# A change to a kernel

A Trainium2 kernel in raw Bass. Each change is traced through the code before it is run; then its result is given, and at the end why.

## The inputs

From the reference program:

~~~python
kernel_name = 'mk_lm_tower_d2_tok_ids1024_r4_f5b028'
~~~

The reference program's inputs, by name, type and shape:

~~~text
x: int32 [4, 512]
L0_tok_weight: float32 [50257, 256]
L0_attn_W_qkva: float32 [768, 256]
L0_attn_gamma: float32 [256]
L0_ffn_q_node_w: float32 [15, 256]
L0_ffn_q_node_b: float32 [15]
L0_ffn_q_w1: float32 [16, 256, 64]
L0_ffn_q_b1: float32 [16, 64]
L0_ffn_q_w2: float32 [16, 64, 256]
L0_ffn_q_b2: float32 [16, 256]
L0_ffn_k_node_w: float32 [15, 256]
L0_ffn_k_node_b: float32 [15]
L0_ffn_k_w1: float32 [16, 256, 64]
L0_ffn_k_b1: float32 [16, 64]
L0_ffn_k_w2: float32 [16, 64, 256]
L0_ffn_k_b2: float32 [16, 256]
L0_ffn_v_node_w: float32 [15, 256]
L0_ffn_v_node_b: float32 [15]
L0_ffn_v_w1: float32 [16, 256, 64]
L0_ffn_v_b1: float32 [16, 64]
L0_ffn_v_w2: float32 [16, 64, 256]
L0_ffn_v_b2: float32 [16, 256]
L1_attn_adaptive_scale: float32 [16]
L1_attn_Wq: float32 [1024, 256]
L1_attn_bq: float32 [1024]
L1_attn_Wk: float32 [1024, 256]
L1_attn_bk: float32 [1024]
L1_attn_Wv: float32 [1024, 256]
L1_attn_bv: float32 [1024]
L1_attn_Wo: float32 [256, 1024]
L1_attn_bo: float32 [256]
L1_attn_gamma: float32 [256]
L1_attn_beta: float32 [256]
L1_ffn_w_gate: float32 [704, 256]
L1_ffn_w_up: float32 [704, 256]
L1_ffn_w_down: float32 [256, 704]
~~~

## The kernel

This version passes the check below. Parts that the changes do not touch are left out, as marked.

~~~python
from contextlib import ExitStack
import concourse.bass as bass
from concourse import mybir
F32 = mybir.dt.float32
F32R = mybir.dt.float32r
U32 = mybir.dt.uint32
I32 = mybir.dt.int32
ALU = mybir.AluOpType
ACT = mybir.ActivationFunctionType
AX = mybir.AxisListType
P = 128
NSEQ, SEQ, D = 4, 512, 256
NBLK = SEQ // P
KD = D // P
SPLIT = 2
E1 = 3 * D
LEAVES, LEAFW, DEPTH = 16, 64, 4
# ... lines 18 to 20 left out
TREE = 32
RT = 3 * TREE
NNODE = 48
FAR = 2.0 ** 120
HEADS, HDIM = 16, 64
PAIRS = HEADS // 2
QUARTERS = 4
UNITS = HEADS * NBLK
FF = 704
FPB = 16
# ... lines 31 to 39 stand in the diff
NCH3 = 8 * 1024 // CH
LN_EPS = 1e-5
class Banks:
    def __init__(self, filled, emptied):
        self.filled_sem, self.emptied_sem = filled, emptied
        self.before = [0] * 8
    def layer(self, order, times=NSEQ):
        if hasattr(self, "place"):
            self.before = [n + self.times * k for n, k in zip(self.before, self.per)]
        self.times = times
        self.place, self.per = {}, [0] * 8
        for what, bank in order:
            assert what not in self.place
            self.place[what] = (bank, self.per[bank])
            self.per[bank] += 1
        return BankLayer(self, dict(self.place), list(self.per), list(self.before))
class BankLayer:
    def __init__(self, banks, place, per, before):
        self.banks, self.place, self.per, self.before = banks, place, per, before
    def count(self, what, b, more):
        bank, n = self.place[what]
        return b * self.per[bank] + (self.before[bank] + n + more)
    def room(self, what, b):
        return self.banks.emptied_sem[self.place[what][0]], self.count(what, b, 1)
    def filled(self, what, b):
        return self.banks.filled_sem[self.place[what][0]], self.count(what, b, 1)
    def emptied(self, what, b):
        return self.banks.emptied_sem[self.place[what][0]], self.count(what, b, 2)
    def fill(self, what):
        return self.banks.filled_sem[self.place[what][0]]
    def empty(self, what):
        return self.banks.emptied_sem[self.place[what][0]]
class Steps:
    def __init__(self, sem):
        self.sem, self.base = sem, 0
    def start(self, b, per):
        self.b, self.per, self.n = b, per, 0
# ... lines 77 to 79 left out
    def link(self, eng, ins):
        self.n += 1
        ins.then_inc(self.sem, 1)
        eng.wait_ge(self.sem, self.b * self.per + (self.base + self.n))
# ... lines 84 to 109 left out
        piece = [("norm", u - norm)] if norm <= u < norm + 11 else []
# ... lines 111 to 118 left out
def build(nc, ids, table, w1qkva, gamma1, node_w, node_b, w2raw, route, b1, b2, w3raw, bq, bk, bv,
          ascale_row, ascale_part, bo, gamma3, beta3, w_gate, w_up, w_down, ident_in, out):
    with ExitStack() as ctx:
        def region(name, cols, dt):
            return ctx.enter_context(nc.sbuf_tensor(name, [P, cols], dt))
        def sem(name):
            return ctx.enter_context(nc.semaphore(name))
        opnd = region("operands", 41472, F32R)
        data = region("data", 10240, F32)
        small = region("small", 600, F32)
        idx = region("token_ids", NSEQ * NBLK, I32)
        def cut(tensor, at, *shape):
            n = 1
            for s in shape:
                n *= s
            ap = tensor[:, at:at + n]
            names = "abcd"[:len(shape)]
            if len(shape) == 1:
                return ap
            return ap.rearrange(f"p ({' '.join(names)}) -> p {' '.join(names)}",
                                **{c: s for c, s in zip(names[1:], shape[1:])})
        def f32(ap):
            return ap.bitcast(F32)
        h = cut(data, 0, NSEQ * NBLK, D)
        xn = cut(data, 4096, NBLK, D)
        A0 = 5120
        raw = cut(data, A0 + 2048, 3, CH)
        gate = cut(data, A0, KD, SEQ)
# ... lines 147 to 149 left out
        xT = cut(opnd, 24576, SPLIT, KD, SEQ)
# ... lines 151 to 168 left out
        p3 = cut(data, A0, 2, SEQ)
        pn3 = cut(data, A0 + 1024, 2, SEQ)
        att = cut(data, A0 + 2048, SEQ)
        att_lo = cut(data, A0 + 2560, SEQ)
        rawl = cut(data, A0, 4, CH)
        xnext = cut(data, A0 + 3840, NBLK, D)
        h_after = cut(data, 0, NSEQ * NBLK + NBLK, D)
        rows3 = cut(data, A0 + 3072, 3, D)
        wgu = cut(opnd, 0, SPLIT, KD, 2 * FF)
# ... lines 178 to 190 stand in the diff
        var_e = small[:, 160:164]
        rstd = small[:, 164:168]
        sdev = small[:, 168:172]
        coef = small[:, 172:176]
        neg_half = small[:, 176:180]
        pos_half = small[:, 180:184]
        gam1 = small[:, 184:186]
# ... lines 198 to 210 left out
        bank = [ctx.enter_context(nc.psum_tensor(f"bank{k}", [P, 512], F32)) for k in range(8)]
        banks = Banks([sem(f"bank_filled{k}") for k in range(8)], [sem(f"bank_emptied{k}") for k in range(8)])
# ... lines 213 to 216 left out
        order = [(("xT", k), k) for k in range(KD)] + [("node", 2), ("selT", 3), ("takT", 4)]
# ... lines 218 to 224 left out
        L3first = banks.layer([(s, {"xT": 4, "Q": 5, "K": 2, "V": 3, "S": 0}[s[0]] + (s[-1] if s[0] in ("xT", "V", "S") else 0))
                               for s in FIRST3], 1)
        order = []
        for s in PE_STEPS3:
            if s[0] == "PV":
                if s[1] % 2 == 0:
                    order.append((("PV", s[1] // 2), 4))
            elif s[0] == "O":
                if s[1] == PAIRS - 1:
                    order.append((("O", s[2]), 6 + s[2]))
# ... lines 235 to 245 stand in the diff
        w1_in = sem("w1_in")
        route_in = sem("route_in")
        route_lo_moved = sem("route_lo_moved")
        raw_in = [sem(f"raw_in{s}") for s in range(4)]
        raw_hi = sem("raw_hi")
        raw_lo = sem("raw_lo")
# ... lines 252 to 254 left out
        var_ready = sem("var_ready")
        rstd_ready = sem("rstd_ready")
# ... lines 257 to 271 left out
        pn_ready = sem("pn_ready")
        att_shift = sem("att_shift")
        att_ready = sem("att_ready")
        att_hi = sem("att_hi")
        at_ready = sem("at_ready")
        w3_prepared_q = sem("w3_prepared_q")
# ... lines 278 to 312 stand in the diff
                m = 0 if kind == "gate" else FF
                return [([(q[:, (n - n0) * D + k * P:(n - n0) * D + (k + 1) * P], (n - n0) * P, P)
                          for n in range(n0, n1)],
                         [(P, 0, (n1 - n0) * P, lambda s, k=k: wgu[:, s, k, m + n0 * P:m + n1 * P])])
                        for k in range(KD)]
            if kind == "tails":
                return [([(q[:, k * P:(k + 1) * P], 0, P)],
                         [(P, m * FTAIL, FTAIL, lambda s, k=k, m=m: wgu[:, s, k, m * FF + 5 * P:(m + 1) * FF])
                          for m in range(2)]) for k in range(KD)]
            cols = slice(part * P, (part + 1) * P)
            return [([(q[:, c * P:c * P + (P if c < FK - 1 else FTAIL)], c % 3 * P, P if c < FK - 1 else FTAIL)
                      for c in range(3 * t, 3 * t + 3)],
                     [(P, c % 3 * P, P, lambda s, c=c: wdn[:, s, c, cols]) if c < FK - 1 else
                      (FTAIL, c % 3 * P, P, lambda s, c=c: wdn[0:FTAIL, s, c, cols])
                      for c in range(3 * t, 3 * t + 3)]) for t in range(2)]
        def w2_flat(part):
# ... lines 329 to 334 stand in the diff
            for rows, c0, c1 in ((P, 0, 3),) if t == 0 else ((P, 3, 5), (FTAIL, 5, 6)):
                yield (hqT[0:rows, part, c0:c1, :],
                       bank[6 + t][0:rows, (c0 - 3 * t) * P:(c1 - 3 * t) * P].rearrange("p (c q) -> p c q", q=P))
        def tree_out(act, f, b):
            for o in range(KD if f < 2 else NBLK):
                act.wait_ge(*L2.filled(("tree", f, o), b))
                if f < 2:
                    act.activation((qT, kT)[f][:, 0, o, :], bank[o][:, :], ACT.Copy,
                                   scale=D ** -0.5 if f == 0 else 1.0).then_inc(tree_hi, 1)
# ... lines 344 to 346 left out
        def _(sp):
            sp.dma_start(idx[:, :], ids).then_inc(ids_in, 16)
            sp.dma_start(raw.rearrange("p a b -> p (a b)"), w1qkva).then_inc(w1_in, 16)
            sp.wait_ge(setup_done, 3)
            for dst, src in ((ident, ident_in), (gam1, gamma1), (nodew[:, :, 0:3 * NODES], node_w),
# ... lines 352 to 354 left out
                sp.dma_start(dst, src).then_inc(consts_in, 16)
            for f in range(3):
                rows = TREE * f
                sp.dma_start(scan.rearrange("p a b -> p (a b)")[0:RT, :], route[f]).then_inc(route_in, 16)
                sp.wait_ge(route_in, 16 * (3 * f + 1))
# ... lines 360 to 362 left out
                sp.wait_ge(route_split, f + 1)
                row = TREE * f + LEAVES + 1
                sp.dma_start(f32(route_w[row:row + 1, f, :]), f32(route_lo[row:row + 1, :])).then_inc(route_lo_moved, 16)
                sp.wait_ge(route_lo_moved, 16 * (f + 1))
            sp.dma_start(cut(data, A0, 3, D)[0:RT], b2).then_inc(consts_in, 16)
            sp.wait_ge(w1_ready, 2)
            with sp.Fori(0, NSEQ) as b:
                for k in range(6):
                    sp.wait_ge(raw_lo, b * 6 + k + 1)
                    sp.dma_start(raw[:, k % 3, :], w2raw[:, bass.ds(b * (6 * CH) + k * CH, CH)]
                                 ).then_inc(raw_in[k % 3], 16)
            for k in range(NCH3):
                if k < 4:
                    sp.wait_ge(*L2.emptied(("PV", 3), NSEQ - 1))
                    if k == 0:
                        sp.wait_ge(*L2.emptied(("PV", 2), NSEQ - 1))
                else:
                    sp.wait_ge(w3_prepared, k - 4 + 1)
# ... lines 381 to 395 stand in the diff
        @block.gpsimd
        def _(pool):
            pool.memset(neg_half, -0.5).then_inc(setup_done, 1)
            pool.memset(pos_half, 0.5).then_inc(setup_done, 1)
            pool.wait_ge(ids_in, 16)
            pool.wait_ge(setup_done, 3)
            def root(b, dst, src, exponent):
                return pool.tensor_tensor(dst, src, exponent, ALU.pow)
# ... lines 404 to 407 left out
            with pool.Fori(0, NSEQ) as b:
                pool.wait_ge(var_ready, b + 1)
                root(b, sdev, mv[:, :, 1], pos_half)
                root(b, rstd, var_e, neg_half).then_inc(rstd_ready, 1)
                for k in range(6):
                    pool.wait_ge(raw_hi, b * 6 + k + 1)
                    at = bass.ds(b * 6 * CH + k * CH, CH)
                    pool.tensor_tensor(w2_flat(1)[:, at], raw[:, k % 3, :], f32(w2_flat(0)[:, at]),
                                       ALU.subtract).then_inc(raw_lo, 1)
            with pool.Fori(0, NSEQ) as b:
                pool.wait_ge(var_ready, b + (NSEQ + 1))
                root(b, rstd, var_e, neg_half).then_inc(rstd_ready, 1)
            pool.wait_ge(var_ready, 2 * NSEQ + 1)
            root(0, rstd, var_e, neg_half).then_inc(rstd_ready, 1)
            def weights(u, b):
                pool.wait_ge(rinv_ready, b * UNITS + (u + 1))
                if u >= 2:
                    pool.wait_ge(*L3.filled(("T", u - 2), b))
                pool.sem_inc(pool_step, 1)
                pool.tensor_scalar(pn3[:, u % 2, :], p3[:, u % 2, :], rinv[:, u % 4:u % 4 + 1], 1.0,
                                   ALU.mult, ALU.mult).then_inc(pn_ready, 1)
            weights(0, 0)
            weights(1, 0)
            with pool.Fori(0, NSEQ) as b:
                for s_ in POOL_STEPS3:
                    if s_[0] == "S":
                        weights(s_[1], b)
                    elif s_[0] == "root":
                        pool.wait_ge(var_ready, b * 2 + (2 * NSEQ + 2))
                        root(b, rstd, var_e, neg_half).then_inc(rstd_ready, 1)
                    elif s_[1] < NBLK:
                        pool.tensor_tensor(xn[:, s_[1], :], xnext[:, s_[1], :], rows3[:, 0, :], ALU.add)
                    else:
                        hb = h[:, bass.ds(b * NBLK + (s_[1] - NBLK), 1), :].rearrange("p a d -> p (a d)")
# ... lines 442 to 450 stand in the diff
                pe.matmul(dst, stat(0), mov(0), start=start, stop=False, **kw)
                pe.matmul(dst, stat(0), mov(1), start=False, stop=False, **kw)
                return pe.matmul(dst, stat(1), mov(0), start=False, stop=stop, **kw)
            def turn_x(L, b, ready, base, per=NBLK):
                for k in range(KD):
                    pe.wait_ge(*L.room(("xT", k), b))
                for i in range(NBLK):
                    if i % (NBLK // per) == 0:
                        pe.wait_ge(ready, b * per + (base + i // (NBLK // per) + 1))
                    for k in range(KD):
                        mm = pe.transpose(bank[L.place[("xT", k)][0]][:, i * P:(i + 1) * P],
                                          xn[:, i, k * P:(k + 1) * P], ident)
                        if i == NBLK - 1:
                            mm.then_inc(L.fill(("xT", k)), 1)
            pe.wait_ge(consts_in, 16 * 10)
            pe.wait_ge(w1_ready, 2)
            with pe.Fori(0, NSEQ) as b:
                turn_x(L1, b, xn_ready, 0)
                for k in range(KD):
                    pe.wait_ge(*L1.emptied(("xT", k), b))
                for c in range(KD):
                    for what, e in (("a", 2 * KD + c), ("kv", KD + c), ("q", c)):
                        pe.wait_ge(*L1.room((what, c), b))
                        dst = bank[L1.place[(what, c)][0]]
                        for k in range(KD):
                            mm = product(dst[:, :], lambda s: w1[:, s, k, e * P:(e + 1) * P],
# ... lines 477 to 480 left out
                for c in range(KD):
                    pe.wait_ge(*L1.emptied(("q", c), b))
                    for i in range(NBLK):
                        mm = pe.transpose(bank[i // 2][:, i % 2 * D + c * P:i % 2 * D + (c + 1) * P],
# ... lines 485 to 584 left out
            def step3(s_, L, b, first):
# ... lines 586 to 627 left out
                elif what == "T":
# ... lines 629 to 631 left out
                    for kb in range(NBLK):
                        mm = pe.transpose(bank[2 + u % 2][:, kb * P:(kb + 1) * P],
                                          pn3[:, u % 2, kb * P:(kb + 1) * P], ident)
                    mm.then_inc(L.fill(s_), 1)
                elif what == "PV":
# ... lines 637 to 642 left out
                    pe.wait_ge(*L.emptied(("T", 2 * s_[1] + 1), b))
                    for kb in range(NBLK):
                        for s in range(SPLIT):
                            mm = pe.matmul(bank[4][:, half * D:(half + 1) * D],
                                           vs[:, head // 4 % 2, kb, head % 4, :], pT3[:, half, s, kb, :],
                                           start=(kb == 0 and s == 0), stop=(kb == NBLK - 1 and s == 1))
                    if half == 1:
                        mm.then_inc(L.fill(("PV", head)), 1)
                elif what == "O":
                    _, pair, t = s_
                    if pair == 0:
                        pe.wait_ge(*L.room(("O", t), b))
                    pe.wait_ge(at_ready, b * PAIRS + pair + 1)
                    for i in (2 * t, 2 * t + 1):
                        mm = product(bank[6 + i // 2][:, i % 2 * D:(i % 2 + 1) * D],
# ... lines 658 to 660 left out
                        if pair == PAIRS - 1 and i % 2:
                            mm.then_inc(L.fill(("O", i // 2)), 1)
            for s_ in FIRST3:
                step3(s_, L3first, 0, True)
            with pe.Fori(0, NSEQ) as b:
                for s_ in PE_STEPS3:
# ... lines 667 to 674 stand in the diff
                        mm = pe.transpose(bank[n_banks % 2][0:rows, at:at + P], src, ident)
# ... lines 676 to 703 stand in the diff
                    for t in range(2):
                        pe.wait_ge(*L4.emptied(("hT", i, t), b))
                    for c in range(FK):
                        rows = P if c < FK - 1 else FTAIL
# ... lines 708 to 717 stand in the diff
        def _(act):
            def x_hi_part(L, b, base, k, scale=None):
                act.wait_ge(*L.filled(("xT", k), b))
                src = bank[L.place[("xT", k)][0]][:, :]
                if scale is None:
                    ins = act.activation(xT[:, 0, k, :], src, ACT.Copy)
                else:
                    ins = act.activation(xT[:, 0, k, :], src, ACT.Identity, scale=scale[:, k:k + 1])
                ins.then_inc(xhi_ready, 1)
            def x_hi(L, b, base, scale=None):
                for k in range(KD):
                    x_hi_part(L, b, base, k, scale)
# ... lines 730 to 733 left out
            with act.Fori(0, NSEQ) as b:
                x_hi(L1, b, 0, gam1)
                for c in range(KD):
                    act.wait_ge(*L1.filled(("a", c), b))
                    act.activation(gate[:, c, :], bank[L1.place[("a", c)][0]][:, :], ACT.Sigmoid
                                   ).then_inc(L1.empty(("a", c)), 1)
# ... lines 740 to 768 left out
            def hi3(s_, L, b, first):
# ... lines 770 to 777 left out
                elif what == "V":
                    _, quarter, t = s_
# ... lines 780 to 796 left out
                elif what == "PV":
                    head = s_[1] // 2
                    act.wait_ge(*L.filled(("PV", head), b))
                    act.activation(att_lo[0:HDIM, :], bank[4][HDIM:P, :], ACT.Identity,
                                   bias=bvs[HDIM:P, head:head + 1]).then_inc(att_shift, 1)
                elif what == "pair":
                        head = 2 * s_[1] + 1
                        act.wait_ge(*L.emptied(("PV", head), b))
# ... lines 805 to 810 left out
                act.activation(w3_flat(0)[:, k * CH:(k + 1) * CH], rawl[:, k % 4, :], ACT.Copy
                               ).then_inc(w3_hi, 1)
            for s_ in FIRST3:
                hi3(s_, L3first, 0, True)
            with act.Fori(0, NSEQ) as b:
                for s_ in ACT_STEPS3:
# ... lines 817 to 848 stand in the diff
                            ins = act.activation(dst, src, ACT.Copy)
                        ins.then_inc(hT_hi, 1)
        @block.vector
        def _(dve):
            steps = Steps(dve_step)
            def link(ins):
                steps.link(dve, ins)
            for k in range(8):
                dve.sem_inc(banks.emptied_sem[k], 1)
            dve.sem_inc(raw_lo, 3)
            def moments(src):
                for i in range(NBLK):
                    ins = dve.bn_stats(stats[:, i, :], src(i))
                link(ins)
                dve.memset(var_e, 0.0)
                for i in range(NBLK):
                    ins = dve.bn_aggr(mv[:, i, :], stats[:, i, :])
                link(ins)
                dve.tensor_scalar(var_e, mv[:, :, 1], LN_EPS, None, ALU.add).then_inc(var_ready, 1)
            def h_at(b, i, n=1):
                ap = h[:, bass.ds(b * NBLK + i, n), :]
                return ap.rearrange("p a d -> p (a d)")
            def normalize(b, mult, done):
                for i in range(NBLK):
                    dve.tensor_scalar(xn[:, i, :], h_at(b, i), mv[:, i, 0:1], mult[:, i:i + 1],
                                      ALU.subtract, ALU.mult).then_inc(done, 1)
            def x_lo_part(L, b, base, k, scale=None):
                dve.wait_ge(*L.filled(("xT", k), b))
                dve.wait_ge(xhi_ready, b * KD + (base + k + 1))
                src = bank[L.place[("xT", k)][0]][:, :]
                if scale is None:
                    ins = dve.tensor_tensor(xT[:, 1, k, :], src, f32(xT[:, 0, k, :]), ALU.subtract)
                else:
                    ins = dve.scalar_tensor_tensor(xT[:, 1, k, :], src, scale[:, k:k + 1],
                                                   f32(xT[:, 0, k, :]), ALU.mult, ALU.subtract)
                ins.then_inc(L.empty(("xT", k)), 1)
            def x_lo(L, b, base, scale=None):
                for k in range(KD):
                    x_lo_part(L, b, base, k, scale)
# ... lines 888 to 1050 left out
            def lo3(s_, L, b, first):
# ... lines 1052 to 1102 left out
                elif what == "PV":
# ... lines 1104 to 1106 left out
                    rows = slice(head % 2 * HDIM, (head % 2 + 1) * HDIM)
# ... lines 1108 to 1118 left out
            for i in range(NBLK):
                dve.tensor_scalar(xnext[:, i, :], h[:, i, :], mv[:, i, 0:1], rstd[:, i:i + 1],
                                  ALU.subtract, ALU.mult).then_inc(xn_ready, 1)
            for s_ in FIRST3 + [("recip", 0), ("recip", 1)]:
                lo3(s_, L3first, 0, True)
            with dve.Fori(0, NSEQ) as b:
# ... lines 1125 to 1127 left out
                for t in range(2):
                    dve.wait_ge(*L3.filled(("O", t), b))
                    x2 = xn[:, 2 * t:2 * t + 2, :].rearrange("p a d -> p (a d)")
                    dve.tensor_tensor(x2, bank[6 + t][:, :], x2, ALU.add).then_inc(L3.empty(("O", t)), 1)
                for t in range(2):
                    dve.wait_ge(*L3.emptied(("O", t), b))
                moments(lambda i: xn[:, i, :])
                for i in range(NBLK):
                    ins = dve.scalar_tensor_tensor(xn[:, i, :], xn[:, i, :], mv[:, i, 0:1], rows3[:, 1, :],
                                                   ALU.subtract, ALU.mult)
                link(ins)
                dve.wait_ge(rstd_ready, b * 2 + (2 * NSEQ + 3))
                for i in range(NBLK):
                    ins = dve.scalar_tensor_tensor(h_at(b, i), xn[:, i, :], rstd[:, i:i + 1], h_at(b, i),
                                                   ALU.mult, ALU.add)
# ... lines 1143 to 1223 stand in the diff
           L0_ffn_k_w2, L0_ffn_k_b2, L0_ffn_v_node_w, L0_ffn_v_node_b, L0_ffn_v_w1, L0_ffn_v_b1, L0_ffn_v_w2,
           L0_ffn_v_b2, L1_attn_adaptive_scale, L1_attn_Wq, L1_attn_bq, L1_attn_Wk, L1_attn_bk, L1_attn_Wv,
           L1_attn_bv, L1_attn_Wo, L1_attn_bo, L1_attn_gamma, L1_attn_beta, L1_ffn_w_gate, L1_ffn_w_up,
           L1_ffn_w_down):
    import numpy as np
    import concourse.bacc as bacc
# ... lines 1230 to 1249 left out
    scale = np.asarray(L1_attn_adaptive_scale)
# ... lines 1251 to 1285 left out
~~~

## The check

Each version is built for the chip and then run in the instruction-level simulator with its race detector on. The run must end, and the outputs must be finite and agree with the reference within bounds. A version can fail by a data race, a semaphore race, a deadlock, NaN or inf, wrong values, a read of memory that it has not written, or a refusal by the build. The simulator fills memory that was never written with NaN and refuses most reads of bytes that still belong to an earlier tile.

## Change 1, to the kernel above

~~~diff
--- before.py
+++ after.py
@@ -31,9 +31,8 @@
 NFB = FF // FPB
 FK = (FF + P - 1) // P
 FTAIL = FF - (FK - 1) * P
-GRID_HALF = 0.75 * 2.0 ** 23
-GRID_ONE = 1.5 * 2.0 ** 23
-GRID_TWO = 3.0 * 2.0 ** 23
+EXPONENT = 0x7F800000
+ROUND = 1.5 * 2.0 ** 22
 BELOW = 1.0 - 2.0 ** -23
 CH = 512
 NCH2 = 3 * 4 * 1024 // CH
@@ -178,13 +177,13 @@
         wdn = cut(opnd, 5632, SPLIT, FK, D)
         hqT = cut(opnd, 8704, SPLIT, FK, P)
         FW = 768
+        w4first = region("first_weights", 2 * D, F32)
         q_x = data[:, A0:A0 + FW]
-        q_a = data[:, A0 + FW:A0 + 2 * FW]
-        q_b = data[:, A0 + 2 * FW:A0 + 3 * FW]
-        q_c = cut(data, A0 + 3 * FW, 2, FW)
-        silu = data[:, A0 + 5 * FW:A0 + 5 * FW + FF]
-        q_max = data[:, A0 + 4544:A0 + 4544 + FW // FPB]
-        q_inv = data[:, A0 + 4592:A0 + 4592 + FW // FPB]
+        silu = data[:, A0 + FW:A0 + 2 * FW]
+        q_a = cut(data, A0 + 2 * FW, 2, FW)
+        q_m = cut(data, A0 + 4 * FW, 2, FW)
+        q_scale = cut(data, A0 + 6 * FW, 2, FW // FPB)
+        q_inv = data[:, A0 + 6 * FW + 96:A0 + 6 * FW + 96 + FW // FPB]
         ident = small[:, 0:128]
         stats = cut(small, 128, NBLK, 6)
         mv = cut(small, 152, NBLK, 2)
@@ -235,11 +234,18 @@
             else:
                 order.append((s, {"S": s[1] % 2, "T": 2 + s[1] % 2}.get(s[0], 5)))
         L3 = banks.layer(order)
-        order = [(("xT", k), k) for k in range(KD)]
+        def gate_up_fills(i):
+            return [((what, i, t), 2 + 2 * m + t) for m, what in enumerate(("gate", "up")) for t in range(2)]
+        turn_fills = [(("xT", k), 6 + k) for k in range(KD)]
+        L4first = banks.layer(turn_fills + gate_up_fills(0), 1)
+        order = []
         for i in range(NBLK):
-            order += [(("gate", i, t), 2 + t) for t in range(2)] + [(("up", i, t), 4 + t) for t in range(2)]
+            order += gate_up_fills(i + 1) if i < NBLK - 1 else turn_fills + gate_up_fills(NBLK)
             order += [(("hT", i, t), 6 + t) for t in range(2)] + [(("down", i), i % 2)]
         L4 = banks.layer(order)
+        def up0_emptied(b):
+            sem_, n = L4.room(("up", 1, 1), b)
+            return sem_, n
         ids_in = sem("ids_in")
         consts_in = sem("consts_in")
         rows_gathered = sem("rows_gathered")
@@ -278,35 +284,41 @@
         w3_hi = sem("w3_hi")
         coef_ready = sem("coef_ready")
         h3_done = sem("h3_done")
-        w4_in = sem("w4_in")
-        w4_abs = sem("w4_abs")
-        w4_quantized = sem("w4_quantized")
+        w4_in = [sem(f"w4_in{s}") for s in range(3)]
+        divided = sem("divided")
+        rounded = sem("rounded")
+        quantized = sem("quantized")
         w4_turned = sem("w4_turned")
         w4_hi = sem("w4_hi")
         w4_split = sem("w4_split")
-        to_abs = sem("to_abs")
-        abs_ready = sem("abs_ready")
-        xq_ready = sem("xq_ready")
-        hq_ready = sem("hq_ready")
         hT_hi = sem("hT_hi")
         stored = sem("stored")
         block = ctx.enter_context(nc.Block())
         out_rows = out.rearrange("b (i p) d -> p (b i) d", p=P)
-        W4_JOBS = [("gate", (0, 3)), ("gate", (3, 5)), ("up", (0, 3)), ("up", (3, 5)), ("tails", None),
+        W4_JOBS = [("gate", (3, 5)), ("gate", (0, 3)), ("up", (0, 3)), ("up", (3, 5)), ("tails", None),
                    ("down", 0), ("down", 1)]
         def w4_width(kind, part):
             return {"tails": D, "down": FF}.get(kind) or (part[1] - part[0]) * D
-        def w4_loads(kind, part):
+        def w4_place(n):
+            return 0 if n == 0 else 1 + n % 2
+        def w4_piece(n):
+            return (w4first, silu, q_x)[w4_place(n)][:, 0:w4_width(*W4_JOBS[n])]
+        def w4_loads(n):
+            kind, part = W4_JOBS[n]
             if kind in ("gate", "up"):
                 n0, n1 = part
                 w = w_gate if kind == "gate" else w_up
-                return [(q_x[:, 0:(n1 - n0) * D].rearrange("p (n k) -> p n k", k=D),
+                return [(w4_piece(n).rearrange("p (n k) -> p n k", k=D),
                          w[n0 * P:n1 * P, :].rearrange("(n p) k -> p n k", p=P))]
             if kind == "tails":
-                return [(q_x[0:FTAIL, 0:D], w_gate[5 * P:FF, :]), (q_x[FTAIL:P, 0:D], w_up[5 * P:FF, :])]
-            return [(q_x[:, 0:FF], w_down[part * P:(part + 1) * P, :])]
-        def w4_loaded(n):
-            return sum(2 if kind == "tails" else 1 for kind, _ in W4_JOBS[:n + 1])
+                return [(w4_piece(n)[0:FTAIL, :], w_gate[5 * P:FF, :]), (w4_piece(n)[FTAIL:P, :], w_up[5 * P:FF, :])]
+            return [(w4_piece(n), w_down[part * P:(part + 1) * P, :])]
+        JOBS4 = [("h", 0), ("h", 1), ("x", 0), ("h", 2), ("x", 1), ("h", 3)]
+        FIRST4 = len(W4_JOBS) + 2
+        def job4(what, i, b, first=False):
+            return len(W4_JOBS) + i if first else b * len(JOBS4) + (FIRST4 + JOBS4.index((what, i)))
+        def slot4(what, i, first=False):
+            return (len(W4_JOBS) + i) % 2 if first else JOBS4.index((what, i)) % 2
         def w4_turns(kind, part, q):
             if kind in ("gate", "up"):
                 n0, n1 = part
@@ -329,6 +341,10 @@
             return cut(opnd, W2 + part * 3 * 4 * 1024, 3 * 4 * 1024)
         def w3_flat(part):
             return cut(opnd, part * 8 * 1024, 8 * 1024)
+        def blocks(ap):
+            return ap.rearrange("p (m k) -> p m k", k=FPB)
+        def wide(ap):
+            return ap.rearrange("p (m a) -> p m a", a=1).to_broadcast([P, ap.shape[1], FPB])
         def x_half(t):
             return xn[:, 2 * t:2 * t + 2, :].rearrange("p a d -> p (a d)")
         def h_parts(part, t):
@@ -381,15 +397,15 @@
                 sp.dma_start(rawl[:, k % 4, :], w3raw[k]).then_inc(raw_in[k % 4], 16)
             for k, src in enumerate((bo, gamma3, beta3)):
                 sp.dma_start(rows3[:, k, :], src.to_broadcast([P, D])).then_inc(rows3_in, 16)
-            sp.wait_ge(h3_done, NSEQ)
-            for n, (kind, part) in enumerate(W4_JOBS):
-                if n:
-                    sp.wait_ge(w4_quantized, n)
-                for dst, src in w4_loads(kind, part):
-                    sp.dma_start(dst, src).then_inc(w4_in, 16)
+            for n in range(len(W4_JOBS)):
+                if n == 1:
+                    sp.wait_ge(h3_done, NSEQ)
+                if n > 2:
+                    sp.wait_ge(divided, n - 1)
+                for dst, src in w4_loads(n):
+                    sp.dma_start(dst, src).then_inc(w4_in[w4_place(n)], 16)
             with sp.Fori(0, NSEQ) as b:
-                sp.wait_ge(*L4.emptied(("down", 2), b))
-                sp.wait_ge(*L4.emptied(("down", 3), b))
+                sp.wait_ge(*L4.emptied(("down", NBLK - 1), b))
                 sp.dma_start(out_rows[:, bass.ds(b * NBLK, NBLK), :], h[:, bass.ds(b * NBLK, NBLK), :]
                              ).then_inc(stored, 16)
             sp.wait_ge(stored, 16 * NSEQ)
@@ -442,9 +458,25 @@
                         pool.tensor_tensor(hb, hb, rows3[:, 2, :], ALU.add)
                 pool.wait_ge(var_ready, b * 2 + (2 * NSEQ + 3))
                 root(b, rstd, var_e, neg_half).then_inc(rstd_ready, 1)
+            def finish(job, slot, n, dst=None):
+                a = q_a[:, slot, 0:n]
+                pool.wait_ge(divided, job + 1)
+                pool.tensor_tensor(a, a, q_m[:, slot, 0:n], ALU.subtract).then_inc(rounded, 1)
+                pool.wait_ge(rounded, job + 1)
+                pool.tensor_tensor(blocks(a if dst is None else dst), blocks(a), wide(q_scale[:, slot, 0:n // FPB]),
+                                   ALU.mult).then_inc(quantized, 1)
+            pool.wait_ge(var_ready, 4 * NSEQ + 2)
+            root(0, rstd, var_e, neg_half).then_inc(rstd_ready, 1)
+            for n, job in enumerate(W4_JOBS):
+                finish(n, n % 2, w4_width(*job))
+            for t in range(2):
+                finish(job4("x", t, 0, True), slot4("x", t, True), 2 * D, x_half(t))
             with pool.Fori(0, NSEQ) as b:
-                pool.wait_ge(var_ready, b + (4 * NSEQ + 2))
-                root(b, rstd, var_e, neg_half).then_inc(rstd_ready, 1)
+                for what, i in JOBS4:
+                    finish(job4(what, i, b), slot4(what, i), *((FF,) if what == "h" else (2 * D, x_half(i))))
+                    if (what, i) == ("h", 0):
+                        pool.wait_ge(var_ready, b + (4 * NSEQ + 3))
+                        root(b, rstd, var_e, neg_half).then_inc(rstd_ready, 1)
         @block.tensor
         def _(pe):
             def product(dst, stat, mov, start, stop, **kw):
@@ -667,8 +699,8 @@
                     step3(s_, L3, b, False)
             n_banks = 0
             for n, (kind, part) in enumerate(W4_JOBS):
-                pe.wait_ge(w4_quantized, n + 1)
-                for turns, _ in w4_turns(kind, part, q_c[:, 0, :]):
+                pe.wait_ge(quantized, n + 1)
+                for turns, _ in w4_turns(kind, part, q_a[:, n % 2, :]):
                     if n_banks >= 2:
                         pe.wait_ge(w4_split, n_banks - 1)
                     for src, at, rows in turns:
@@ -676,28 +708,41 @@
                     mm.then_inc(w4_turned, 1)
                     n_banks += 1
             pe.wait_ge(w4_split, n_banks)
+            def turn_x4(L, b, first=False):
+                for k in range(KD):
+                    pe.wait_ge(*L.room(("xT", k), b))
+                for t in range(2):
+                    pe.wait_ge(quantized, job4("x", t, b, first) + 1)
+                    for i in (2 * t, 2 * t + 1):
+                        for k in range(KD):
+                            mm = pe.transpose(bank[L.place[("xT", k)][0]][:, i * P:(i + 1) * P],
+                                              xn[:, i, k * P:(k + 1) * P], ident)
+                            if i == NBLK - 1:
+                                mm.then_inc(L.fill(("xT", k)), 1)
+            def gate_up(L, i, b):
+                if i % NBLK == 0:
+                    for k in range(KD):
+                        pe.wait_ge(*L.emptied(("xT", k), b))
+                cols = slice(i % NBLK * P, (i % NBLK + 1) * P)
+                for m, what in enumerate(("gate", "up")):
+                    for t in range(2):
+                        pe.wait_ge(*L.room((what, i, t), b))
+                        lo = m * FF + t * (FF // 2)
+                        for k in range(KD):
+                            mm = product(bank[2 + 2 * m + t][:, 0:FF // 2], lambda s: xT[:, s, k, cols],
+                                         lambda s: wgu[:, s, k, lo:lo + FF // 2], k == 0, k == KD - 1)
+                        mm.then_inc(L.fill((what, i, t)), 1)
+            turn_x4(L4first, 0, True)
+            gate_up(L4first, 0, 0)
             with pe.Fori(0, NSEQ) as b:
-                turn_x(L4, b, xq_ready, 0, 2)
-                for k in range(KD):
-                    pe.wait_ge(*L4.emptied(("xT", k), b))
-                def gate_up(i):
-                    for m, what in enumerate(("gate", "up")):
-                        for t in range(2):
-                            pe.wait_ge(*L4.room((what, i, t), b))
-                            lo = m * FF + t * (FF // 2)
-                            for k in range(KD):
-                                mm = product(bank[2 + 2 * m + t][:, 0:FF // 2],
-                                             lambda s: xT[:, s, k, i * P:(i + 1) * P],
-                                             lambda s: wgu[:, s, k, lo:lo + FF // 2], k == 0, k == KD - 1)
-                            mm.then_inc(L4.fill((what, i, t)), 1)
                 def turn_h(i):
-                    pe.wait_ge(hq_ready, b * NBLK + i + 1)
+                    pe.wait_ge(quantized, job4("h", i, b) + 1)
                     for t in range(2):
                         pe.wait_ge(*L4.room(("hT", i, t), b))
                         for c in range(3 * t, 3 * t + 3):
                             rows = P if c < FK - 1 else FTAIL
                             mm = pe.transpose(bank[6 + t][0:rows, c % 3 * P:c % 3 * P + P],
-                                              q_c[:, i % 2, c * P:c * P + rows], ident)
+                                              q_a[:, slot4("h", i), c * P:c * P + rows], ident)
                         mm.then_inc(L4.fill(("hT", i, t)), 1)
                 def down(i):
                     pe.wait_ge(*L4.room(("down", i), b))
@@ -708,10 +753,12 @@
                         mm = product(bank[i % 2][:, 0:D], lambda s: hqT[0:rows, s, c, :],
                                      lambda s: wdn[0:rows, s, c, :], c == 0, c == FK - 1)
                     mm.then_inc(L4.fill(("down", i)), 1)
-                gate_up(0)
                 for i in range(NBLK):
-                    if i + 1 < NBLK:
-                        gate_up(i + 1)
+                    if i < NBLK - 1:
+                        gate_up(L4, i + 1, b)
+                    else:
+                        turn_x4(L4, b)
+                        gate_up(L4, NBLK, b)
                     turn_h(i)
                     down(i)
         @block.scalar
@@ -817,32 +864,25 @@
                     hi3(s_, L3, b, False)
             n_banks = 0
             for n, (kind, part) in enumerate(W4_JOBS):
-                act.wait_ge(w4_in, 16 * w4_loaded(n))
-                if n:
-                    act.wait_ge(w4_quantized, n)
-                w = w4_width(kind, part)
-                act.activation(q_a[:, 0:w], q_x[:, 0:w], ACT.Abs).then_inc(w4_abs, 1)
-                for _, parts in w4_turns(kind, part, q_c[:, 0, :]):
+                for _, parts in w4_turns(kind, part, q_a[:, n % 2, :]):
                     act.wait_ge(w4_turned, n_banks + 1)
                     for rows, at, cols, dst in parts:
                         ins = act.activation(dst(0), bank[n_banks % 2][0:rows, at:at + cols], ACT.Copy)
                     ins.then_inc(w4_hi, 1)
                     n_banks += 1
+            def gates(L, i, b):
+                for t in range(2):
+                    act.wait_ge(*L.filled(("gate", i, t), b))
+                    act.activation(silu[:, t * (FF // 2):(t + 1) * (FF // 2)], bank[2 + t][:, 0:FF // 2],
+                                   ACT.Silu).then_inc(L.empty(("gate", i, t)), 1)
+            x_hi(L4first, 0, (3 * NSEQ + 1) * KD)
+            gates(L4first, 0, 0)
             with act.Fori(0, NSEQ) as b:
-                def magnitude(src):
-                    act.activation(q_a[:, 0:src.shape[1]], src, ACT.Abs).then_inc(abs_ready, 1)
-                act.wait_ge(to_abs, b + 1)
-                magnitude(x_half(0))
-                act.wait_ge(xq_ready, b * 2 + 1)
-                magnitude(x_half(1))
-                x_hi(L4, b, (3 * NSEQ + 1) * KD)
                 for i in range(NBLK):
-                    for t in range(2):
-                        act.wait_ge(*L4.filled(("gate", i, t), b))
-                        act.activation(silu[:, t * (FF // 2):(t + 1) * (FF // 2)], bank[2 + t][:, 0:FF // 2],
-                                       ACT.Silu).then_inc(L4.empty(("gate", i, t)), 1)
-                    act.wait_ge(*L4.emptied(("up", i, 1), b))
-                    magnitude(q_x[:, 0:FF])
+                    if i == NBLK - 1:
+                        x_hi(L4, b, (3 * NSEQ + 2) * KD)
+                    act.wait_ge(*(L4.emptied(("up", i, 1), b) if i else up0_emptied(b)))
+                    gates(L4, i + 1, b)
                     for t in range(2):
                         act.wait_ge(*L4.filled(("hT", i, t), b))
                         for dst, src in h_parts(0, t):
@@ -1143,81 +1183,113 @@
                 ins.then_inc(h3_done, 1)
                 steps.end()
             dve.wait_ge(h3_done, NSEQ)
-            def quantize(x, n, out_, b_, magnitude_ready):
-                nb = n // FPB
-                amax, inv, a, c = q_max[:, 0:nb], q_inv[:, 0:nb], q_a[:, 0:n], b_[:, 0:n]
-                mid = q_b[:, 0:n]
-                def blocks(ap):
-                    return ap.rearrange("p (m k) -> p m k", k=FPB)
-                def wide(ap):
-                    return ap.rearrange("p (m a) -> p m a", a=1).to_broadcast([P, nb, FPB])
-                link(dve.tensor_reduce(amax, blocks(x), AX.X, ALU.max, apply_absolute_value=True))
-                link(dve.tensor_scalar(amax, amax, 1.0 / 6.0, 1e-12, ALU.mult, ALU.max))
-                link(dve.reciprocal(inv, amax))
-                link(dve.tensor_scalar(inv, inv, BELOW, None, ALU.mult))
-                dve.wait_ge(*magnitude_ready)
-                link(dve.tensor_tensor(blocks(a), blocks(a), wide(inv), ALU.mult))
-                dve.tensor_scalar(mid, a, 2.0, 4.0, ALU.max, ALU.min)
-                link(dve.tensor_scalar(c, a, 2.0, GRID_HALF, ALU.min, ALU.add))
-                link(dve.tensor_scalar(mid, mid, GRID_ONE, GRID_ONE, ALU.add, ALU.subtract))
-                link(dve.scalar_tensor_tensor(c, c, GRID_HALF, mid, ALU.subtract, ALU.add))
-                link(dve.tensor_scalar(mid, a, 4.0, GRID_TWO, ALU.max, ALU.add))
-                link(dve.scalar_tensor_tensor(c, mid, GRID_TWO + 6.0, c, ALU.subtract, ALU.add))
-                link(dve.tensor_tensor(blocks(c), blocks(c), wide(amax), ALU.mult))
-                return dve.scalar_tensor_tensor(out_[:, 0:n].bitcast(U32), x.bitcast(U32), 0x80000000,
-                                                c.bitcast(U32), ALU.bitwise_and, ALU.bitwise_or)
-            QLINKS = 11
-            n_banks = 0
-            steps.start(0, QLINKS * len(W4_JOBS))
-            for n, (kind, part) in enumerate(W4_JOBS):
-                dve.wait_ge(w4_in, 16 * w4_loaded(n))
-                w = w4_width(kind, part)
-                quantize(q_x[:, 0:w], w, q_c[:, 0, :], q_c[:, 1, :], (w4_abs, n + 1)).then_inc(w4_quantized, 1)
-                for _, parts in w4_turns(kind, part, q_c[:, 0, :]):
-                    dve.wait_ge(w4_hi, n_banks + 1)
-                    for rows, at, cols, dst in parts:
-                        ins = dve.tensor_tensor(dst(1), bank[n_banks % 2][0:rows, at:at + cols], f32(dst(0)),
-                                                ALU.subtract)
-                    ins.then_inc(w4_split, 1)
-                    n_banks += 1
+            def quantize(x, n, slot):
+                scale, inv = q_scale[:, slot, 0:n // FPB], q_inv[:, 0:n // FPB]
+                a, m = q_a[:, slot, 0:n], q_m[:, slot, 0:n]
+                link(dve.tensor_reduce(scale, blocks(x), AX.X, ALU.max, apply_absolute_value=True))
+                link(dve.tensor_scalar(scale, scale, 1.0 / 6.0, 1e-12, ALU.mult, ALU.max))
+                link(dve.reciprocal(inv, scale))
+                link(dve.scalar_tensor_tensor(blocks(a), blocks(x), BELOW, wide(inv), ALU.mult, ALU.mult))
+                link(dve.tensor_scalar(m.bitcast(U32), a.bitcast(U32), EXPONENT, None, ALU.bitwise_and))
+                link(dve.tensor_scalar(m, m, 1.0, ROUND, ALU.max, ALU.mult))
+                dve.tensor_tensor(a, a, m, ALU.add).then_inc(divided, 1)
+            QLINKS = 6
+            def norm_part(b, part, first=False):
+                def block_of(i):
+                    if first:
+                        return h[:, i, :]
+                    return h_after[:, bass.ds(b * NBLK + (NBLK + i), 1), :].rearrange("p a d -> p (a d)")
+                if part < 2:
+                    for i in (2 * part, 2 * part + 1):
+                        ins = dve.bn_stats(stats[:, i, :], block_of(i))
+                    if part == 1:
+                        link(ins)
+                        dve.memset(var_e, 0.0)
+                        for i in range(NBLK):
+                            ins = dve.bn_aggr(mv[:, i, :], stats[:, i, :])
+                        link(ins)
+                        dve.tensor_scalar(var_e, mv[:, :, 1], LN_EPS, None, ALU.add).then_inc(var_ready, 1)
+                else:
+                    dve.wait_ge(rstd_ready, 4 * NSEQ + 2 if first else b + (4 * NSEQ + 3))
+                    for i in range(NBLK):
+                        ins = dve.tensor_scalar(xn[:, i, :], block_of(i), mv[:, i, 0:1], rstd[:, i:i + 1],
+                                                ALU.subtract, ALU.mult)
+                    link(ins)
+            def hidden(L, i, b):
+                for t in range(2):
+                    cols = slice(t * (FF // 2), (t + 1) * (FF // 2))
+                    dve.wait_ge(*L.filled(("up", i, t), b))
+                    dve.wait_ge(*L.emptied(("gate", i, t), b))
+                    ins = dve.tensor_tensor(q_x[:, cols], bank[4 + t][:, 0:FF // 2], silu[:, cols], ALU.mult)
+                    ins.then_inc(L.empty(("up", i, t)), 1)
+            steps.start(0, 3 + QLINKS * (len(W4_JOBS) + 2))
+            norm_part(0, 0, True)
+            norm_part(0, 1, True)
+            pieces = [piece for n, (kind, part) in enumerate(W4_JOBS)
+                      for piece in [(n, parts) for _, parts in w4_turns(kind, part, q_a[:, n % 2, :])]]
+            def split_weights(n):
+                for k, (job, parts) in enumerate(pieces):
+                    if job == n:
+                        dve.wait_ge(w4_hi, k + 1)
+                        for rows, at, cols, dst in parts:
+                            ins = dve.tensor_tensor(dst(1), bank[k % 2][0:rows, at:at + cols], f32(dst(0)),
+                                                    ALU.subtract)
+                        ins.then_inc(w4_split, 1)
+            for n, job in enumerate(W4_JOBS):
+                if n >= 2:
+                    split_weights(n - 2)
+                dve.wait_ge(w4_in[w4_place(n)], 16 * sum(len(w4_loads(k)) for k in range(n + 1)
+                                                         if w4_place(k) == w4_place(n)))
+                quantize(w4_piece(n), w4_width(*job), n % 2)
+            norm_part(0, 2, True)
+            for t in range(2):
+                split_weights(len(W4_JOBS) - 2 + t)
+                quantize(x_half(t), 2 * D, slot4("x", t, True))
             steps.end()
+            x_lo(L4first, 0, (3 * NSEQ + 1) * KD)
+            hidden(L4first, 0, 0)
             with dve.Fori(0, NSEQ) as b:
-                steps.start(b, 2 + (2 + NBLK) * QLINKS)
-                JOBS = 2 + NBLK
-                moments(lambda i: h_at(b, i))
-                dve.wait_ge(rstd_ready, b + (4 * NSEQ + 2))
-                for i in range(NBLK):
-                    ins = dve.tensor_scalar(xn[:, i, :], h_at(b, i), mv[:, i, 0:1], rstd[:, i:i + 1],
-                                            ALU.subtract, ALU.mult)
-                ins.then_inc(to_abs, 1)
-                dve.wait_ge(to_abs, b + 1)
-                for t in range(2):
-                    quantize(x_half(t), 2 * D, x_half(t), q_c[:, 1, :], (abs_ready, b * JOBS + t + 1)
-                             ).then_inc(xq_ready, 1)
-                x_lo(L4, b, (3 * NSEQ + 1) * KD)
-                def add_down(i):
-                    dve.wait_ge(*L4.filled(("down", i), b))
-                    dve.tensor_tensor(h_at(b, i), bank[i % 2][:, 0:D], h_at(b, i), ALU.add
-                                      ).then_inc(L4.empty(("down", i)), 1)
-                for i in range(NBLK):
-                    for t in range(2):
-                        cols = slice(t * (FF // 2), (t + 1) * (FF // 2))
-                        dve.wait_ge(*L4.filled(("up", i, t), b))
-                        dve.wait_ge(*L4.emptied(("gate", i, t), b))
-                        dve.tensor_tensor(q_x[:, cols], bank[4 + t][:, 0:FF // 2], silu[:, cols], ALU.mult
-                                          ).then_inc(L4.empty(("up", i, t)), 1)
-                    dve.wait_ge(*L4.emptied(("up", i, 1), b))
-                    quantize(q_x[:, 0:FF], FF, q_c[:, i % 2, :], q_c[:, i % 2, :],
-                             (abs_ready, b * JOBS + (3 + i))).then_inc(hq_ready, 1)
+                steps.start(b, 3 + len(JOBS4) * QLINKS)
+                def hidden_quantized(i):
+                    dve.wait_ge(*(L4.emptied(("up", i, 1), b) if i else up0_emptied(b)))
+                    quantize(q_x[:, 0:FF], FF, slot4("h", i))
+                def tokens_quantized(t):
+                    if t:
+                        dve.wait_ge(quantized, job4("x", 0, b) + 1)
+                    quantize(x_half(t), 2 * D, slot4("x", t))
+                def hidden_split(i):
                     for t in range(2):
                         dve.wait_ge(*L4.filled(("hT", i, t), b))
                         dve.wait_ge(hT_hi, b * (2 * NBLK) + (2 * i + t + 1))
                         for (dst, src), (hi, _) in zip(h_parts(1, t), h_parts(0, t)):
                             ins = dve.tensor_tensor(dst, src, f32(hi), ALU.subtract)
                         ins.then_inc(L4.empty(("hT", i, t)), 1)
-                    if i:
-                        add_down(i - 1)
-                add_down(NBLK - 1)
+                def add_down(i):
+                    dve.wait_ge(*L4.filled(("down", i), b))
+                    dve.tensor_tensor(h_at(b, i), bank[i % 2][:, 0:D], h_at(b, i), ALU.add
+                                      ).then_inc(L4.empty(("down", i)), 1)
+                hidden_quantized(0)
+                norm_part(b, 0)
+                norm_part(b, 1)
+                hidden(L4, 1, b)
+                hidden_split(0)
+                hidden_quantized(1)
+                norm_part(b, 2)
+                add_down(0)
+                hidden(L4, 2, b)
+                tokens_quantized(0)
+                hidden_split(1)
+                hidden_quantized(2)
+                tokens_quantized(1)
+                add_down(1)
+                hidden(L4, 3, b)
+                hidden_split(2)
+                x_lo(L4, b, (3 * NSEQ + 2) * KD)
+                hidden_quantized(3)
+                add_down(2)
+                hidden(L4, NBLK, b)
+                hidden_split(3)
+                add_down(3)
                 steps.end()
 def kernel(x, L0_tok_weight, L0_attn_W_qkva, L0_attn_gamma, L0_ffn_q_node_w, L0_ffn_q_node_b, L0_ffn_q_w1,
            L0_ffn_q_b1, L0_ffn_q_w2, L0_ffn_q_b2, L0_ffn_k_node_w, L0_ffn_k_node_b, L0_ffn_k_w1, L0_ffn_k_b1,
~~~

### Trace

1. The diff, hunk by hunk.
- Constants: three GRID values become `EXPONENT` and `ROUND`.
- Buffers: new region `first_weights`. The `q_*` and `silu` views are recut in `data`, with two slots for `q_a`, `q_m`, `q_scale`.
- Banks: L4 splits into `L4first` (once) and `L4`. xT moves to banks 6/7, and `up0_emptied` is added.
- Semaphores: `w4_in[3]`, `divided`, `rounded`, `quantized` replace seven. The job tables are new.
- sp: job 0 loads before `h3_done`, and one store wait goes.
- Pool: `finish` does the subtract and the scaling, and the roots are renumbered.
- PE, ACT, DVE: prologue plus a loop that works one token block ahead; ACT's Abs is removed.

2. Space. `opnd` 41472·4 = 165888 B, `data` 40960, `small` 2400, `token_ids` 64, new region 512·4 = 2048. The sum is 211360 B per partition. The Trainium skill's SBUF page leaves about 208 KiB, so about 1,500 B remain. Regions in left-out lines cannot be counted; the printed ones fit.

3. Views from A0: q_x [0,768), silu [768,1536), q_a [1536,3072), q_m [3072,4608), q_scale [4608,4704), q_inv [4704,4752). All lie below 5120 and are disjoint. Jobs 1, 3, 5 go to q_x (768, 512, 704 columns). Jobs 2, 4, 6 go to silu (768, 256, 704). Job 0 is `gate (3,5)`, 512 columns, exactly the new region.

4. Loads. Job 3 waits `divided >= 2`, so job 1 has left q_x; job 6 waits 5, so job 4 has left silu. DVE waits: place 2 at 16, 32, 48; place 1 at 16, 48, 64. Can job 4's two DMAs mix with job 2's count? Job 4 is issued after `divided >= 3`, after DVE saw job 2's 16, and its own wait asks for the full total of 48. Closed.

5. Does the rounding keep the grid? For |a|<2, m = 1·1.5·2^22, and the sum's spacing is 0.5. For 2≤|a|<4, m = 1.5·2^23, spacing 1. For 4≤|a|<6, m = 3·2^23, spacing 2. These are the old magic numbers. Tie 5 goes to 4 either way, and a negative a keeps its sign through the subtraction. `x*BELOW*inv` differs from `x*(inv*BELOW)` only in last-bit rounding. A zero block gives exponent 0, lifted to 1 by max. The mask is a bitwise op on U32 views, exact on raw bits by the skill's DVE scalar-operand page. How the builder encodes the integer immediate in `tensor_scalar` is not printed.

6. Link counts. `quantize` has six links and a seventh instruction raising `divided`. `norm_part` has 2 + 1. Prologue: 3 + 6·9 = 57, matching `3 + QLINKS*(7+2)`. Loop: 3 + 6·6 = 39, matching. `steps.end` is left out.

7. Job numbers. Prologue jobs are 0..6, then x0 = 7, x1 = 8. The loop starts at b·6+9 in order h0,h1,x0,h2,x1,h3. DVE calls `hidden_quantized(0)`, (1), `tokens_quantized(0)`, (2), tokens (1), (3): the same order as Pool. At b=0, h0 waits `divided >= 10`; at b=3, h3 waits 33 = 9+24. Both agree.

8. Slot reuse. Weights: `split_weights(n-2)` waits `w4_hi`, raised after PE turned job n-2, which needed `quantized`. So Pool's reads of q_a, q_m, q_scale and PE's reads are over. Prologue x0 uses slot 1 after job 5's split; x1 uses slot 0 after job 6's. x1 (job 8) and h0 (job 9) both use slot 0: is Pool still in it? `x_lo(L4first)` waits for xT filled, which PE raises only after `quantized >= 9`. In the loop the slots are 0,1,0,1,0,1. x0 follows `hidden_split(0)`, h2 follows split 1, and h3 follows split 2. x1 reuses slot 0 directly after x0, and `dve.wait_ge(quantized, job4("x", 0, b) + 1)` closes it. The next h0 comes after `x_lo(L4, b)`.

9. Pool's own chain. The subtract raises `rounded`, and the multiply waits for it. All operands are SBUF fp32, so no PSUM is touched. Its write into `x_half(t)` follows DVE's linked last read of that half.

10. Bank counts. `L4first` gives one fill to each of banks 2..7. L4 per iteration: banks 2–5 four fills, 6–7 five (hT0,hT1,hT2,xT,hT3), 0–1 two. PE order GU1,H0,D0,GU2,H1,D1,GU3,H2,D2,X,GU4,H3,D3 matches. `up0_emptied` is the room of ("up",1,1): at b=0 the prologue fill emptied, at b=2 up(4,1) of b=1 emptied. Right bank, right number.

11. Deadlock walk, middle trip. GU2 needs hidden1. H1 needs h1 and hT0 emptied (split0). DVE add0 needs D0, which needs only split0 and the previous add2. hidden2 needs GU2 and ACT gates(2), which needs up1 emptied. split1 needs H1. hidden3 needs GU3, issued after D1, which needs split1, already passed. split2 needs H2. X needs split2 and `quantized` of x1, issued earlier by DVE. x_lo needs ACT's x_hi, after hT2. GU4 needs x_lo. hidden4 needs gates(4), which needs up3 emptied. H3 needs Q3 and x_lo. No cycle. Pool's root sits after h0; DVE raises `var_ready` before h1 and waits for rstd after Q1. It closes.

12. Overwrites in the loop. ACT writes xT only after xT filled, hence after GU3's matmuls, which complete in order by the TensorE page. hqT for i+1 is written after H(i+1), which follows D(i). silu is rewritten after up(i,1) emptied. q_x is rewritten by `hidden` after quantize's linked reads. `xn` is rewritten by `norm_part(b,2)` after the previous x_lo proved PE's turns done.

13. The last trip reads ahead: at b=3 `h_after` blocks 16..19 are columns 4096..5119, which is `xn`, written and finite. In bounds (20 blocks), in place, and its products GU4 are emptied by hidden4 and never stored.

14. Removed ACT Abs: did it order ACT's old reads of banks 0/1 before PE's weight turns? The remaining path runs exp → DVE recip → `rinv_ready` → Pool weights → final root → `rstd_ready` → DVE, then `divided` → `quantized` → PE. The step lists are left out, so completeness for the trailing units cannot be read; the printed prologue has recip 0 and 1 paired with weights 0 and 1, which fits this path. DVE's writes over xnext and rows3 come after the same rstd wait. DVE also waited for O filled, so att and the real units' pn3 reads are over.

15. Norm counters: `var_ready` reaches 4·NSEQ+1 in L3, then +2 in the prologue and b+4·NSEQ+3 in the loop, on both engines. xhi bases are (3·NSEQ+1)·KD, then (3·NSEQ+2)·KD, one token set later. The store waits only for down 3, raised by DVE's last add; the Vector queue is strict FIFO with the earlier adds ahead, and blocks 0 and 1 relied on a later add before.

16. Weighing. No fault was followed to a failure. The riskiest new access is DVE's reuse of slot 0 for x1 straight after x0, closed by the `quantized` wait. Remaining doubts are the margin of about 1,500 B, the integer immediate, and the ordering once carried by Abs. The forecast is a pass.

Verdict before the run: it passes the check (chance of passing: 81 in 100).

### Result

The version passed the check.

## Why change 1 passed

A near version failed with a semaphore race:

~~~text
SemaphoreRace: DVE (I-6894) waits for semaphore $157 w4_in >= 16, which can be met by SP (I-180) (incremented it to 16) and also by SP (I-183) (incremented it to 48): on hardware the wait may pass after either.
~~~

From that version to this one (the hunks that bear on the fault; 6 others are left out):

~~~diff
--- before.py
+++ after.py
@@ -286,5 +285,5 @@
         coef_ready = sem("coef_ready")
         h3_done = sem("h3_done")
-        w4_in = sem("w4_in")
+        w4_in = [sem(f"w4_in{s}") for s in range(3)]
         divided = sem("divided")
         rounded = sem("rounded")
@@ -301,6 +300,8 @@
         def w4_width(kind, part):
             return {"tails": D, "down": FF}.get(kind) or (part[1] - part[0]) * D
+        def w4_place(n):
+            return 0 if n == 0 else 1 + n % 2
         def w4_piece(n):
-            return (w4first if n == 0 else (silu, q_x)[n % 2])[:, 0:w4_width(*W4_JOBS[n])]
+            return (w4first, silu, q_x)[w4_place(n)][:, 0:w4_width(*W4_JOBS[n])]
         def w4_loads(n):
             kind, part = W4_JOBS[n]
@@ -403,8 +404,7 @@
                     sp.wait_ge(divided, n - 1)
                 for dst, src in w4_loads(n):
-                    sp.dma_start(dst, src).then_inc(w4_in, 16)
+                    sp.dma_start(dst, src).then_inc(w4_in[w4_place(n)], 16)
             with sp.Fori(0, NSEQ) as b:
-                sp.wait_ge(*L4.emptied(("down", 2), b))
-                sp.wait_ge(*L4.emptied(("down", 3), b))
+                sp.wait_ge(*L4.emptied(("down", NBLK - 1), b))
                 sp.dma_start(out_rows[:, bass.ds(b * NBLK, NBLK), :], h[:, bass.ds(b * NBLK, NBLK), :]
                              ).then_inc(stored, 16)
@@ -1241,5 +1239,6 @@
                 if n >= 2:
                     split_weights(n - 2)
-                dve.wait_ge(w4_in, 16 * sum(len(w4_loads(k)) for k in range(n + 1)))
+                dve.wait_ge(w4_in[w4_place(n)], 16 * sum(len(w4_loads(k)) for k in range(n + 1)
+                                                         if w4_place(k) == w4_place(n)))
                 quantize(w4_piece(n), w4_width(*job), n % 2)
             norm_part(0, 2, True)
~~~

The fragile place is the weight loads. Jobs 0, 1 and 2 have no wait on `divided` between them, because `if n > 2:` starts that wait at job 3, so all three can be in flight before DVE has consumed the first. In the near version they shared one `w4_in`. DVE's wait `w4_in >= 16` could be met by I-180 (to 16) or by I-183 (to 48), likely the loads of jobs 0 and 2.

Here `w4_place` gives job 0 semaphore 0, jobs 1, 3, 5 semaphore 2 and jobs 2, 4, 6 semaphore 1. Within a semaphore, `sp.wait_ge(divided, n - 1)` holds job 3 until job 1 is consumed, job 4 until job 2, and so on. DVE therefore waits for 16, then 16, 32, 48 on semaphore 2 and 16, 48, 64 on semaphore 1. Job 4's two loads are covered by the full 48.

The rule behind the message: a wait must not be meetable by an increment that it did not count, unless that increment is ordered after the wait or after the increments that the wait counted. The Trainium skill's DMA page agrees: two DMAs in flight on one semaphore can fill each other's count, so each in-flight slot needs its own semaphore.

On a chip. No chip run of this version is shown, and a pass in the simulator leaves that open.

The trace in hindsight. The forecast was right. Step 4 decided it: its totals 16, 32, 48 and 16, 48, 64 recount correctly, and it ties job 3 to `divided >= 2`. It asked only about job 4 against job 2, and did not say that jobs 0, 1 and 2 fly together, which is why three semaphores are needed. Step 16 ranked slot 0 of `q_a` as riskiest instead; that access is indeed closed by the `quantized` wait. Step 14 rested on left-out step lists, step 6 on the left-out `steps.end`, and step 5 left the integer immediate open. The result settles that the build accepts the immediate and the space, and that the checker finds no race where Abs was removed.

To carry over. When loads are issued further ahead of their consumer, list which DMAs can be in flight together and check that each slot waited for separately has its own semaphore, with reuse gated by a wait on the consumer and the wait count covering every load of a job.
